# A change to a kernel

A Trainium2 kernel in raw Bass. Each change is traced through the code before it is run; then its result is given, and at the end why.

## The inputs

From the reference program:

~~~python
kernel_name = 'mk_gnn_preln_d4_gnn_r64_a08bd0'
~~~

The reference program's inputs, by name, type and shape:

~~~text
x: float32 [50000, 128]
src: int32 [12500]
dst: int32 [12500]
L0_gnn_W: float32 [128, 128]
L0_gnn_source_scorer: float32 [8, 1, 16]
L0_gnn_target_scorer: float32 [8, 1, 16]
L1_gnn_ctx: float32 [1, 64]
L1_gnn_W1: float32 [128, 128]
L1_gnn_b1: float32 [128]
L1_gnn_W2: float32 [128, 128]
L1_gnn_b2: float32 [128]
L1_gnn_Wg: float32 [64, 128]
L1_gnn_bg: float32 [128]
L1_gnn_Wb: float32 [64, 128]
L2_gnn_W_msg1: float32 [256, 128]
L2_gnn_b_msg1: float32 [128]
L2_gnn_W_msg2: float32 [128, 128]
L2_gnn_b_msg2: float32 [128]
L2_gnn_W_upd1: float32 [256, 128]
L2_gnn_b_upd1: float32 [128]
L2_gnn_W_upd2: float32 [128, 128]
L2_gnn_b_upd2: float32 [128]
L3_gnn_W1: float32 [128, 256]
L3_gnn_b1: float32 [256]
L3_gnn_W2: float32 [256, 128]
L3_gnn_b2: float32 [128]
~~~

## The kernel

This version passes the check below. Parts that the changes do not touch are left out, as marked.

~~~python
import concourse.bass as bass
from concourse import mybir
from contextlib import ExitStack, contextmanager
from collections import namedtuple
def gnn_four_layers(nc, T, out):
    f32, i32, bf16 = mybir.dt.float32, mybir.dt.int32, mybir.dt.bfloat16
    ALU = mybir.AluOpType
    ACT = mybir.ActivationFunctionType
    AX = mybir.AxisListType
    x_in, src_in, dst_in = T["x"], T["src"], T["dst"]
    N, D = x_in.shape
    E = src_in.shape[0]
    H, F = T["L0_gnn_source_scorer"].shape[0], T["L0_gnn_source_scorer"].shape[2]
    P = 125
    TG = 4
    GR = P * TG
    NT, NG = E // P, E // GR
    ND = N // GR
# ... lines 19 to 21 left out
    GW = D + 2 * H
    FW = H + D
    MW = D + H + 1
# ... lines 25 to 46 left out
    def rows(t):
# ... lines 48 to 57 left out
        gp.indirect_dma_start(dst, None, table, bass.IndirectOffsetOnAxis(index, 0), bounds_check=limit,
                              oob_is_err=False).then_inc(sem, 16)
    top = ExitStack()
    with top:
        def sb(name, shape, dt=f32, ctx=top):
            return ctx.enter_context(nc.sbuf_tensor(name, shape, dt))
# ... lines 64 to 83 left out
        w31 = sb("w31", [128, 2 * D])
        w32 = sb("w32", [128, 2, D])
# ... lines 86 to 88 left out
        b31_col = sb("b31_col", [128, 2])
# ... lines 90 to 98 left out
        dst_f = sb("dst_f", [128, NT])
# ... lines 100 to 105 left out
        psum = top.enter_context(nc.psum_tensor("psum", [128, 8, 512], f32))
        with phase() as ctx:
# ... lines 108 to 146 left out
            def _(sp):
                def load(dst, src):
                    n_w[0] += 16
                    sp.dma_start(dst, src).then_inc(s_w, 16)
# ... lines 151 to 212 left out
                def step(ins):
                    steps[0] += 1
                    ins.then_inc(s_v, 1)
                    v.wait_ge(s_v, steps[0])
# ... lines 217 to 271 left out
        C = 20
# ... lines 273 to 289 left out
        SL = 5
        SI = NG // SL
        assert NG % SL == 0 and ND % SL == 0
        def in_order(eng, turn, groups=NG):
            with eng.Fori(0, groups // SL) as i:
                for b in range(SL):
                    turn(i, b, SL * i + b)
        def staggered(eng, step, most, groups=NG, size=SL):
            def run(i, t, turn=None):
                def late(k):
                    c, b = divmod(t - k, size)
                    if turn is None or 0 <= size * (turn + c) + b < groups:
                        yield i + c, b, size * (i + c) + b
                step(late)
            whole = groups // size
            peeled = min(whole, -(-most // size))
            for turn in range(peeled):
                for t in range(size):
                    run(turn, t, turn)
            if whole > peeled:
                with eng.Fori(peeled, whole) as i:
                    for t in range(size):
                        run(i, t)
            for t in range(most):
                run(whole, t, whole)
        def reused(n):
            return n - SL + 1 + C
        def ln_stats(v, x, ln, s, k):
            for t in range(TG):
                last = v.bn_stats(ln.st[0:P, t, :], x[0:P, t, :])
# ... lines 320 to 322 left out
            for t in range(TG):
                last = v.bn_aggr(ln.mv[0:P, t, :], ln.st[0:P, t, :])
# ... lines 325 to 331 left out
        def ln_apply(v, x, ln, scale, xn, done):
            for t in range(TG):
                last = v.tensor_scalar(xn[0:P, t, :], x[0:P, t, :], ln.mv[0:P, t, 0:1], scale[0:P, t:t + 1],
# ... lines 335 to 337 left out
        def ln_apply_first(v, x, ln, xn, done, shifted):
            v.scalar_tensor_tensor(ln.shift[0:P, TV:TG], ln.mv[0:P, TV:TG, 0], -1.0, ln.rstd[0:P, TV:TG],
                                   ALU.mult, ALU.mult).then_inc(shifted, 1)
            for t in range(TV):
                last = v.tensor_scalar(xn[0:P, t, :], x[0:P, t, :], ln.mv[0:P, t, 0:1], ln.rstd[0:P, t:t + 1],
                                       ALU.subtract, ALU.mult)
            last.then_inc(done, 1)
        def ln_apply_rest(act, x, ln, xn, done):
            for t in range(TV, TG):
                last = act.activation(xn[0:P, t, :], x[0:P, t, :], ACT.Identity, bias=ln.shift[0:P, t:t + 1],
# ... lines 348 to 357 left out
        def transposes(pe, ps, x):
            for t in range(TG):
                last = pe.transpose(ps[:, t * P:(t + 1) * P], x[0:P, t, :], ident[0:P, 0:P])
            return last
        def rows_times(pe, ps, cols, w, start=True, stop=True):
            for t in range(TG):
                last = pe.matmul(ps[0:P, t * D:(t + 1) * D], cols[:, t * P:(t + 1) * P], w, start=start,
                                 stop=start or (stop and t == TG - 1))
            return last
        def bias_rows(pe, ps, which):
            pe.matmul(ps[0:P, :], ones3[:, 0:P], bias_parts[:, which, :], start=True, stop=False)
        def flat(x):
            return x.rearrange("p t d -> p (t d)")
        def bank(b):
            return psum[:, b, :]
        with phase() as ctx:
# ... lines 374 to 379 left out
            hT = sb("f_hT", [128, L, GR], ctx=ctx)
# ... lines 381 to 411 left out
                def step(late):
                    for i, b, n in late(2):
                        v.wait_ge(s.rstd, n + 1 + C)
                        v.wait_ge(s.tr, n + 1 - L + C)
                        ln_apply(v, xr[:, b], ln[b], ln[b].rstd, xn[:, b], s.xn)
                    for i, b, n in late(0):
                        v.wait_ge(d_x[b], landed(i))
                        ln_stats(v, xr[:, b], ln[b], s, n)
                staggered(v, step, 2, UNITS, L)
            @blk.tensor
            def _(pe):
                def step(late):
# ... lines 424 to 427 left out
                    for i, b, n in late(1):
# ... lines 429 to 431 left out
                        for h in range(4):
                            last = pe.matmul(psum[0:P, 2 + 2 * q + h // 2, h % 2 * 256:h % 2 * 256 + GW],
# ... lines 434 to 438 left out
            def _(act):
                def step(late):
# ... lines 441 to 444 left out
                    for i, b, n in late(1):
# ... lines 446 to 450 left out
                        ps = psum[0:P, 2 + 2 * q:4 + 2 * q, :].rearrange("p a (h c) -> p (a h) c", h=2)
# ... lines 452 to 495 left out
        def row_chain(prefix, src, groups, L, dst=None, taps=None, map_reads=False):
            with phase() as ctx:
                K = 3
                LAYERS = 2 if taps else 3
                KU = 2 if taps else 4
                R = 5
# ... lines 502 to 507 left out
                hT = sb(prefix + "_hT", [128, 2, GR], ctx=ctx)
# ... lines 509 to 610 left out
                def _(pe):
# ... lines 612 to 614 left out
                    with pe.Fori(0, NI) as i:
                        for t in range(PRODUCTS + 2):
                            if 0 <= t - 1 < PRODUCTS:
                                c = t - 1
                                pe.wait_ge(s.hT, row_of(i, c) + 1 + C)
                                for half, w in enumerate(W_COL[c // L]):
                                    pe.wait_ge(s.uT, col_of(i, c, half) - 1 + C)
                                    pe.matmul(col_bank(c, half)[:, 0:GR], w, hT[:, c % 2, :],
                                              start=True, stop=True).then_inc(s.u, 1)
                            if t < PRODUCTS:
                                pe.wait_ge(s.xn, norm_of(i, t) + 1 + C)
                                pe.wait_ge(s.xa, norm_of(i, t) + 1 + C)
                                pe.wait_ge(s.hT, row_of(i, t) - 1 + C)
                                transposes(pe, bank(t % 2), xn[:, t % L]).then_inc(s.tr, 1)
                            if t >= 2:
                                r, k = t - 2, (t - 2) // L
                                pe.wait_ge(s.uT, col_of(i, r, halves(r) - 1) + 1 + C)
                                if k == 0:
                                    pe.wait_ge(s.leaky, L * i + r + 1 + C)
                                pe.wait_ge(s.res, row_of(i, r) - 1 + C)
                                ps = bank(4 + r % 2)
                                bias_rows(pe, ps, BIAS[k])
                                for half, w in enumerate(W_ROW[k]):
                                    last = rows_times(pe, ps, uT[:, r % R, half], w, start=False,
                                                      stop=half == len(W_ROW[k]) - 1)
                                last.then_inc(s.rows, 1)
                                if taps and k == 0:
                                    pe.wait_ge(s.hid, L * i + r - 1 + C)
                                    for c in range(TG):
                                        last = pe.transpose(bank(6 + r % 2)[0:P, c * D:(c + 1) * D],
                                                            uT[:, r % R, 0, c * P:(c + 1) * P], ident[:, :])
                                    last.then_inc(s.htr, 1)
                @blk.scalar
                def _(act):
                    FUNC = ((ACT.Identity, b1_col), (ACT.Silu, bu1_col), (ACT.Relu, b31_col))
                    with act.Fori(0, NI) as i:
                        for t in range(-1, TASKS + 4):
                            if 0 <= t - 1 < PRODUCTS:
                                c = t - 1
                                f, bias = FUNC[c // L]
                                for half in range(halves(c)):
                                    act.wait_ge(s.u, col_of(i, c, half) + 1 + C)
                                    act.activation(uT[:, c % R, half, :], col_bank(c, half)[:, 0:GR],
                                                   f, bias=bias[:, half:half + 1]).then_inc(s.uT, 1)
                            if 0 <= t < PRODUCTS:
                                act.wait_ge(s.tr, row_of(i, t) + 1 + C)
                                act.activation(hT[:, t % 2, :], bank(t % 2)[:, 0:GR], ACT.Relu).then_inc(s.hT, 1)
# ... lines 662 to 667 left out
                            if taps and 0 <= t - 3 < L:
# ... lines 669 to 671 left out
                                act.activation(flat(hid[0:P, b]), bank(6 + b % 2)[0:P], ACT.Copy).then_inc(s.hid, 1)
# ... lines 673 to 676 left out
        row_chain("e", slots(xsrc_d), NG, 5, taps=[slots(xn0_src), slots(xn2_src), slots(xn3_src), slots(hid_src)],
                  map_reads=True)
        LAYERS = range(3)
        CHAIN = 2 * len(LAYERS)
        def node_chain(ctx, prefix, first, groups, banks):
# ... lines 682 to 684 left out
            hT = sb(prefix + "_hT", [128, len(LAYERS), GR], ctx=ctx)
            uT = sb(prefix + "_uT", [128, 4, GR], ctx=ctx)
            ln = [ln_buffers(ctx, f"{prefix}{k}", SL) for k in LAYERS]
            s = [counters(ctx, f"{prefix}{k}", "st mv var rstd order shift xn xa tr hT u uT leaky rows res") for k in LAYERS]
            d_x = dma_counters(ctx, prefix + "_x_loaded", SL)
            d_out = dma_counters(ctx, prefix + "_out_stored", SL)
            src, dst = rows(x_in), rows(out)
            W_COL = ((w1[:, :],), (wu1[:, 0, :],), (w31[:, 0:D], w31[:, D:2 * D]))
            W_ROW = ((w2g[:, :],), (wu2[:, :],), (w32[:, 0, :], w32[:, 1, :]))
            BIAS = (BIAS_OUT1, BIAS_U2, BIAS_32)
            FUNC = ((ACT.Identity, b1_col), (ACT.Silu, bu1_col), (ACT.Relu, b31_col))
            TR, COL, ROW = banks
            def rows_in(k, b):
                return xin[:, b] if k == 0 else res[:, b]
            def load(sp, i, b, n):
                sp.wait_ge(s[0].res, reused(n))
                move(sp, xin[:, b], src[n + first], d_x[b])
            def stored(sp):
                for b in range(SL):
                    sp.wait_ge(d_out[b], before(groups // SL))
            def begin(v):
                for k in LAYERS:
                    start(v, s[k])
                for one in (*d_x, *d_out):
                    v.sem_inc(one, DONE)
            def norms(v, late):
                for k in LAYERS:
                    for i, b, n in late(2 * k + 1):
                        v.wait_ge(s[k].rstd, n + 1 + C)
                        v.wait_ge(s[k].tr, n + C)
                        ln_apply_first(v, rows_in(k, b), ln[k][b], xn[:, k], s[k].xn, s[k].shift)
                for i, b, n in late(0):
                    v.wait_ge(d_x[b], landed(i))
                    ln_stats(v, xin[:, b], ln[0][b], s[0], n)
            def residuals(v, late):
                for k in LAYERS:
                    for i, b, n in late(2 * k + 2):
                        v.wait_ge(s[k].rows, n + 1 + C)
                        if k == 0:
                            v.wait_ge(d_out[b], before(i))
                        v.tensor_tensor(flat(res[0:P, b]), flat(rows_in(k, b)[0:P]), bank(ROW[k])[0:P],
                                        ALU.add).then_inc(s[k].res, 1)
                        if k + 1 < len(LAYERS):
                            v.wait_ge(s[k].res, n + 1 + C)
                            ln_stats(v, res[:, b], ln[k + 1][b], s[k + 1], n)
            def leaky(v, late):
                for i, b, n in late(1):
                    v.wait_ge(s[0].uT, n + 1 + C)
                    v.scalar_tensor_tensor(uT[:, 0, :], uT[:, 0, :], 0.2, uT[:, 0, :], ALU.mult, ALU.max).then_inc(s[0].leaky, 1)
            def powers(gp, late, lag=0):
                for k in LAYERS:
                    for i, b, n in late(2 * k + lag):
                        ln_power(gp, ln[k][b], s[k], n)
            def free(pe, late, uses, banks, me, counter):
                for u, (k, half, per_group) in enumerate(uses):
                    if banks[u] == banks[me]:
                        for i, b, n in late(2 * k + (1 if u < me else 2)):
                            pe.wait_ge(counter[k], per_group * n + half + 1 + C)
            TR_USES = [(k, 0, 1) for k in LAYERS]
            COL_USES = [(k, half, len(W_COL[k])) for k in LAYERS for half in range(len(W_COL[k]))]
            def products(pe, late):
                for k in LAYERS:
                    for i, b, n in late(2 * k + 1):
                        pe.wait_ge(s[k].xn, n + 1 + C)
                        pe.wait_ge(s[k].xa, n + 1 + C)
                        free(pe, late, TR_USES, TR, k, [one.hT for one in s])
                        transposes(pe, bank(TR[k]), xn[:, k]).then_inc(s[k].tr, 1)
                for u, (k, half, per_group) in enumerate(COL_USES):
                    for i, b, n in late(2 * k + 1):
                        pe.wait_ge(s[k].hT, n + 1 + C)
                        free(pe, late, COL_USES, COL, u, [one.uT for one in s])
                        pe.matmul(bank(COL[u])[:, 0:GR], W_COL[k][half], hT[:, k, :], start=True, stop=True).then_inc(s[k].u, 1)
                for k in LAYERS:
                    for i, b, n in late(2 * k + 1):
                        pe.wait_ge(s[k].uT, len(W_COL[k]) * (n + 1) + C)
                        if k == 0:
                            pe.wait_ge(s[0].leaky, n + 1 + C)
                        pe.wait_ge(s[k].res, n + C)
                        bias_rows(pe, bank(ROW[k]), BIAS[k])
                        for half, w in enumerate(W_ROW[k]):
                            last = rows_times(pe, bank(ROW[k]), uT[:, k + half], w, start=False,
                                              stop=half == len(W_ROW[k]) - 1)
                        last.then_inc(s[k].rows, 1)
            def evacuations(act, late):
                for k in LAYERS:
                    for i, b, n in late(2 * k + 1):
                        act.wait_ge(s[k].tr, n + 1 + C)
                        act.activation(hT[:, k, :], bank(TR[k])[:, 0:GR], ACT.Relu).then_inc(s[k].hT, 1)
                for u, (k, half, per_group) in enumerate(COL_USES):
                    for i, b, n in late(2 * k + 1):
                        f, bias = FUNC[k]
                        act.wait_ge(s[k].u, per_group * n + half + 1 + C)
                        act.activation(uT[:, k + half, :], bank(COL[u])[:, 0:GR], f, bias=bias[:, half:half + 1]).then_inc(s[k].uT, 1)
                for i, b, n in late(CHAIN):
                    act.wait_ge(s[2].res, n + 1 + C)
                    move(act, res[:, b], dst[n + first], d_out[b], store=True)
            def norms_rest(act, late):
                for k in LAYERS:
                    for i, b, n in late(2 * k):
                        act.wait_ge(s[k].shift, n + 1 + C)
# ... lines 785 to 795 stand in the diff
                in_order(sp, lambda i, b, n: chain.load(sp, i, b, n), groups)
                chain.stored(sp)
            @blk.vector
            def _(v):
                chain.begin(v)
                def step(late):
                    chain.norms(v, late)
                    chain.residuals(v, late)
                    chain.leaky(v, late)
                staggered(v, step, CHAIN, groups)
            @blk.gpsimd
            def _(gp):
                staggered(gp, lambda late: chain.powers(gp, late), CHAIN, groups)
            @blk.tensor
            def _(pe):
                staggered(pe, lambda late: chain.products(pe, late), CHAIN, groups)
            @blk.scalar
            def _(act):
                def step(late):
                    chain.evacuations(act, late)
                    chain.norms_rest(act, late)
                staggered(act, step, CHAIN, groups)
        def tiles(n):
            return bass.ds(TG * n, TG)
        def select(v, which, out, n):
            return v.tensor_tensor(out[0:P].rearrange("p (t q) -> p t q", q=P),
                                   dst_bc[0:P, bass.ds(GR * n, GR)].rearrange("p (t q) -> p t q", q=P),
                                   which[0:P, tiles(n)].unsqueeze(2).broadcast_to((P, TG, P)), ALU.is_equal)
        def run_sums(pe, ps, m, sel):
            for t in range(TG):
                last = pe.matmul(ps[:, t * P:(t + 1) * P], m[0:P, t, :], sel[0:P, t * P:(t + 1) * P],
                                 start=True, stop=True)
            return last
        def run_carry(v, ps, sums, s, b, n, tiles=range(TG)):
            for t in tiles:
                before_it = sums[:, b, t * P - 1:t * P] if t else sums[:, (b - 1) % SL, GR - 1:GR]
                v.wait_ge(s.sum, TG * n + t + 1 + C)
                v.scalar_tensor_tensor(sums[:, b, t * P:(t + 1) * P],
                                       same_bc[:, bass.ds(GR * n + t * P, P)], before_it,
                                       ps[:, t * P:(t + 1) * P], ALU.mult, ALU.add).then_inc(s.sum, 1)
        def stage_indices(gp, cur, which, s, n, k=1):
# ... lines 837 to 839 left out
        with phase() as ctx:
# ... lines 841 to 848 left out
            sel = sb("a_sel", [128, GR], ctx=ctx)
# ... lines 850 to 852 left out
            agg = sb("a_agg", [128, SL, TG, D], ctx=ctx)
            deg = sb("a_deg", [128, SL, TG], ctx=ctx)
            dv = sb("a_dv", [128, SL, TG], ctx=ctx)
            sc = sb("a_sc", [128, SL, TG], ctx=ctx)
            ln = ln_buffers(ctx, "a", SL)
            s = counters(ctx, "a", "cur order z zn ez el w msg ones sel selc tot1 totc rw agg x1 deg dv dvs dvl st mv var rstd sc g1n g1")
            d_fs = dma_counters(ctx, "a_fs", SL)
            d_fd = dma_counters(ctx, "a_fd", SL)
            d_xd = dma_counters(ctx, "a_xd", SL)
# ... lines 862 to 868 stand in the diff
                def step(late):
                    for i, b, n in late(0):
                        gp.wait_ge(s.msg, reused(n))
                        gp.sem_inc(s.order, 1)
                        gp.wait_ge(d_xd[b], 16 * TG * i + 16)
                        gp.sem_inc(s.order, 1)
                        stage_indices(gp, cur[0:P, b], slice(SRC, DST + 1), s, n)
                        for t in range(TG):
                            gather(gp, fs[0:P, b, t, :], feat_tab, cur[0:P, b, 0, t:t + 1], N - 1, d_fs[b])
# ... lines 878 to 883 left out
                    chain.powers(gp, late)
# ... lines 885 to 892 left out
                staggered(gp, step, CHAIN)
            @blk.vector
            def _(v):
# ... lines 896 to 901 left out
                chain.begin(v)
                def step(late):
                    chain.norms(v, late)
                    chain.residuals(v, late)
                    chain.leaky(v, late)
# ... lines 907 to 916 left out
                    for i, b, n in late(0):
                        v.wait_ge(s.tot1, TG * n + C)
                        select(v, dst_f, sel, n).then_inc(s.sel, 1)
                        select(v, carry_f, selc, n).then_inc(s.selc, 1)
# ... lines 921 to 939 left out
                    for i, b, n in late(1):
                        v.wait_ge(s.agg, n + 1 + C)
                        v.wait_ge(d_xd[b], 16 * TG * (i + 1) + 16)
                        v.tensor_tensor(flat(xd[0:P, b]), flat(xd[0:P, b]), flat(agg[0:P, b]), ALU.add).then_inc(s.x1, 1)
# ... lines 944 to 951 left out
                staggered(v, step, CHAIN)
            @blk.scalar
            def _(act):
                def step(late):
                    chain.evacuations(act, late)
# ... lines 957 to 959 left out
                    for i, b, n in late(4):
                        act.wait_ge(s.g1n, n + 1 + C)
                        act.activation(flat(agg[0:P, b]), flat(agg[0:P, b]), ACT.Relu).then_inc(s.g1, 1)
# ... lines 963 to 968 left out
                    chain.norms_rest(act, late)
                staggered(act, step, CHAIN)
            @blk.tensor
            def _(pe):
                def step(late):
                    chain.products(pe, late)
                    for i, b, n in late(0):
                        pe.wait_ge(s.sel, n + 1 + C)
                        pe.wait_ge(s.selc, n + 1 + C)
                        pe.wait_ge(s.msg, n + 1 + C)
                        for t in range(TG):
                            ps = bank(t % 2)[0:P, 0:MW]
                            pe.wait_ge(s.totc, TG * n + t - 1 + C)
                            pe.matmul(ps, sel[0:P, t * P:(t + 1) * P], msg[0:P, b, t, :], start=True, stop=False)
                            pe.wait_ge(s.totc, TG * n + t + C)
                            prev = tot[0:P, b, t - 1, :] if t else tot[0:P, (b - 1) % SL, TG - 1, :]
                            pe.matmul(ps, selc[0:P, t * P:(t + 1) * P], prev, start=False, stop=True).then_inc(s.tot1, 1)
                staggered(pe, step, CHAIN)
            @blk.sync
            def _(sp):
                def step(late):
                    for i, b, n in late(0):
                        chain.load(sp, i, b, n)
                    for i, b, n in late(4):
                        sp.wait_ge(s.g1, n + 1 + C)
                        move(sp, xd[:, b], x1v[n], d_x1[b], store=True)
                        move(sp, agg[:, b], t1v[n], d_g1[b], store=True)
                staggered(sp, step, 4)
                chain.stored(sp)
# ... lines 998 to 1000 left out
        def convolution(prefix, first, nb_view, self_view, over_tab, x_view, out_views):
            with phase() as ctx:
                hs = sb(prefix + "_hs", [128, SL, TG, D], ctx=ctx)
                gd = sb(prefix + "_gd", [128, SL, TG, D], ctx=ctx)
                xd = None if first else sb(prefix + "_xd", [128, SL, TG, D], ctx=ctx)
                m = sb(prefix + "_m", [128, SL, TG, D], ctx=ctx)
                sel = sb(prefix + "_sel", [128, SL, GR], ctx=ctx)
                sums = sb(prefix + "_sums", [128, SL, GR], ctx=ctx)
# ... lines 1009 to 1020 left out
                PS_OUT = SL
                blk = ctx.enter_context(nc.Block())
                @blk.sync
                def _(sp):
                    def turn(i, b, n):
                        sp.wait_ge(s.m, reused(n))
                        move(sp, hs[:, b], nb_view[n], d_hs[b])
                        move(sp, gd[:, b], self_view[n], d_gd[b])
                        if not first:
                            sp.wait_ge(s.u, TG * (n - SL + 1) + C)
                            move(sp, xd[:, b], x_view[n], d_xd[b])
# ... lines 1032 to 1034 left out
                    def step(late):
                        for i, b, n in late(0):
                            gp.wait_ge(d_hs[b], landed(i))
                            gp.sem_inc(s.order, 1)
                            stage_indices(gp, cur[0:P, b], SRC_SLOT, s, n)
                            for t in range(TG):
                                gather(gp, hs[0:P, b, t, :], over_tab, cur[0:P, b, t:t + 1], E - 1, d_ov[b])
                        if not first:
                            for i, b, n in late(5):
                                ln_power(gp, ln[b], s, n)
# ... lines 1045 to 1096 left out
                    def step(late):
                        for i, b, n in late(0):
                            pe.wait_ge(s.sel, n + 1 + C)
                            pe.wait_ge(s.m, n + 1 + C)
                            pe.wait_ge(s.sum, TG * (n - SL + 1) + 1 + C)
                            run_sums(pe, bank(b), m[:, b], sel[:, b]).then_inc(s.ps, 1)
                        for i, b, n in late(2):
                            pe.wait_ge(s.sum, TG * (n + 1) + 1 + C)
                            pe.wait_ge(s.u, TG * n + C)
                            rows_times(pe, bank(PS_OUT), sums[:, b], w1[:, :] if first else w2g[:, :]).then_inc(s.rows, 1)
                    staggered(pe, step, 2)
                @blk.scalar
                def _(act):
                    def turn(i, b, n):
                        if first:
                            act.wait_ge(s.leaky, n + 1 + C)
                            act.wait_ge(s.dl, n + 1 + C)
                            act.wait_ge(d_o[b], before(i))
                            for t in range(TG):
                                last = act.activation(o[0:P, b, t, :], u[0:P, b, t, :], ACT.Copy,
                                                      scale=dl[0:P, b, t:t + 1])
                            last.then_inc(s.o, 1)
                        act.wait_ge(s.o, n + 1 + C)
                        move(act, o[:, b], out_views[0][n], d_o[b], store=True)
                        if not first:
                            move(act, u[:, b], out_views[1][n], d_u[b], store=True)
# ... lines 1123 to 1127 left out
        def message_layer():
            with phase() as ctx:
                hs = sb("m_hs", [128, SL, TG, D], ctx=ctx)
# ... lines 1131 to 1137 left out
                sel = sb("m_sel", [128, SL, GR], ctx=ctx)
                sums = sb("m_sums", [128, SL, GR], ctx=ctx)
                sc = sb("m_sc", [128, SL, TG], ctx=ctx)
                ln = ln_buffers(ctx, "m", SL)
                s = counters(ctx, "m", "cur order trs sT trd dT u v rows m sel ps sum u2 w rows2 x st mv var rstd sc gn g")
# ... lines 1143 to 1149 left out
                PS_S, PS_D, PS_U, PS_MSG, PS_SUM, PS_U2, PS_UPD = range(7)
                blk = ctx.enter_context(nc.Block())
                @blk.sync
                def _(sp):
                    def step(late):
                        for i, b, n in late(0):
                            sp.wait_ge(s.trs, reused(n))
                            move(sp, hs[:, b], hsv[n], d_hs[b])
                        for i, b, n in late(2):
                            sp.wait_ge(d_x3[b], before(i))
                            move(sp, xd[:, b], xdv[n], d_xd[b])
                    staggered(sp, step, 2)
                @blk.gpsimd
                def _(gp):
                    def step(late):
                        for i, b, n in late(0):
                            gp.wait_ge(d_hs[b], landed(i))
                            gp.sem_inc(s.order, 1)
                            gp.wait_ge(s.trd, reused(n))
                            gp.sem_inc(s.order, 1)
                            stage_indices(gp, cur[0:P, b], slice(SRC_SLOT, DST_SLOT + 1), s, n)
                            for t in range(TG):
                                gather(gp, hs[0:P, b, t, :], tab3, cur[0:P, b, 0, t:t + 1], E - 1, d_ov[b])
                            for t in range(TG):
                                gather(gp, hd[0:P, b, t, :], tab3, cur[0:P, b, 1, t:t + 1], E - 1, d_hd[b])
                        for i, b, n in late(4):
                            ln_power(gp, ln[b], s, n)
                    staggered(gp, step, 4)
                @blk.vector
                def _(v):
                    start(v, s, d_hs, d_xd, d_x3, d_g)
                    v.memset(sums[:, :, :], 0.0).then_inc(s.sum, 1)
                    v.wait_ge(s.sum, 1 + C)
                    def step(late):
# ... lines 1184 to 1188 left out
                        for i, b, n in late(0):
                            v.wait_ge(s.ps, reused(n))
                            select(v, dst_f, sel[:, b], n).then_inc(s.sel, 1)
                        for i, b, n in late(1):
                            v.wait_ge(s.rows, n + 1 + C)
                            v.wait_ge(d_g[b], before(i))
                            v.tensor_copy(flat(m[0:P, b]), bank(PS_MSG)[0:P]).then_inc(s.m, 1)
                        for i, b, n in late(2):
                            v.wait_ge(s.rows2, n + 1 + C)
                            v.wait_ge(d_xd[b], landed(i))
                            v.tensor_tensor(flat(xd[0:P, b]), flat(xd[0:P, b]), bank(PS_UPD)[0:P], ALU.add).then_inc(s.x, 1)
                        for i, b, n in late(1):
                            v.wait_ge(s.ps, n + 1 + C)
                            run_carry(v, bank(PS_SUM), sums, s, b, n)
# ... lines 1203 to 1205 left out
                    staggered(v, step, 5)
                @blk.tensor
                def _(pe):
                    def step(late):
                        for i, b, n in late(2):
# ... lines 1211 to 1213 left out
                            pe.matmul(bank(PS_U2)[:, 0:GR], wu1[:, 1, :], sums[:, b, :], start=False, stop=True).then_inc(s.u2, 1)
                        for i, b, n in late(1):
# ... lines 1216 to 1218 left out
                            rows_times(pe, bank(PS_MSG), vT[:, b], wm2[:, :], start=False).then_inc(s.rows, 1)
                        for i, b, n in late(2):
# ... lines 1221 to 1223 left out
                            rows_times(pe, bank(PS_UPD), vT[:, b], wu2[:, :], start=False).then_inc(s.rows2, 1)
                        for i, b, n in late(1):
                            pe.wait_ge(s.sel, n + 1 + C)
                            pe.wait_ge(s.m, n + 1 + C)
                            pe.wait_ge(s.sum, TG * n + 1 + C)
                            run_sums(pe, bank(PS_SUM), m[:, b], sel[:, b]).then_inc(s.ps, 1)
                        for i, b, n in late(0):
# ... lines 1231 to 1233 left out
                            transposes(pe, bank(PS_S), hs[:, b]).then_inc(s.trs, 1)
# ... lines 1235 to 1242 left out
                    staggered(pe, step, 2)
                @blk.scalar
                def _(act):
                    def step(late):
                        for i, b, n in late(5):
                            act.wait_ge(s.gn, n + 1 + C)
                            act.activation(flat(m[0:P, b]), flat(m[0:P, b]), ACT.Relu).then_inc(s.g, 1)
                        for i, b, n in late(2):
                            act.wait_ge(s.u2, n + 1 + C)
                            act.activation(vT[:, b, :], bank(PS_U2)[:, 0:GR], ACT.Silu, bias=bu1_col[:, 0:1]).then_inc(s.w, 1)
                        for i, b, n in late(0):
                            act.wait_ge(s.trs, n + 1 + C)
                            act.activation(sT[:, b, :], bank(PS_S)[:, 0:GR], ACT.Relu).then_inc(s.sT, 1)
                            act.wait_ge(s.trd, n + 1 + C)
                            act.activation(dT[:, b, :], bank(PS_D)[:, 0:GR], ACT.Relu).then_inc(s.dT, 1)
                            act.wait_ge(s.u, n + 1 + C)
                            act.activation(vT[:, b, :], bank(PS_U)[:, 0:GR], ACT.Silu, bias=bm1_col[:, 0:1]).then_inc(s.v, 1)
# ... lines 1260 to 1263 left out
                    staggered(act, step, 5)
                    for b in range(SL):
                        act.wait_ge(d_g[b], before(SI))
                        act.wait_ge(d_x3[b], before(SI))
        def isomorphism_layer():
            with phase() as ctx:
                hs = sb("g_hs", [128, SL, TG, D], ctx=ctx)
                gd = sb("g_gd", [128, SL, TG, D], ctx=ctx)
# ... lines 1272 to 1281 stand in the diff
                d_xd = dma_counters(ctx, "g_xd", SL)
# ... lines 1283 to 1299 stand in the diff
                        for i, b, n in late(0):
                            gp.wait_ge(d_hs[b], landed(i))
                            gp.sem_inc(s.order, 1)
# ... lines 1303 to 1308 stand in the diff
                            gp.tensor_copy(at[0:P, b], idx[0:P, LAST, tiles(n)]).then_inc(s.at, 1)
                            gp.wait_ge(s.at, n + 1 + C)
                            gp.sem_inc(s.order, 1)
                            gp.wait_ge(s.x, n + 1 + C)
                            gp.sem_inc(s.order, 1)
                            for t in range(TG):
                                gp.indirect_dma_start(out, bass.IndirectOffsetOnAxis(at[0:P, b, t:t + 1], 0),
                                                      xd[0:P, b, t, :], None, bounds_check=N - 1,
# ... lines 1317 to 1323 stand in the diff
                def _(v):
# ... lines 1325 to 1338 stand in the diff
                        for i, b, n in late(1):
# ... lines 1340 to 1377 stand in the diff
        isomorphism_layer()
_INS = ['x', 'src', 'dst', 'L0_gnn_W', 'L0_gnn_source_scorer', 'L0_gnn_target_scorer', 'L1_gnn_ctx', 'L1_gnn_W1',
        'L1_gnn_b1', 'L1_gnn_W2', 'L1_gnn_b2', 'L1_gnn_Wg', 'L1_gnn_bg', 'L1_gnn_Wb', 'L2_gnn_W_msg1',
        'L2_gnn_b_msg1', 'L2_gnn_W_msg2', 'L2_gnn_b_msg2', 'L2_gnn_W_upd1', 'L2_gnn_b_upd1', 'L2_gnn_W_upd2',
        'L2_gnn_b_upd2', 'L3_gnn_W1', 'L3_gnn_b1', 'L3_gnn_W2', 'L3_gnn_b2']
def kernel(**inputs):
    import numpy as _np
    import concourse.bacc as _bacc
    from concourse import mybir as _mybir
# ... lines 1387 to 1394 left out
    out = nc.dram_tensor("out_x", shape, _mybir.dt.float32, kind="ExternalOutput").ap()
# ... lines 1396 to 1398 left out
~~~

## The check

Each version is built for the chip and then run in the instruction-level simulator with its race detector on. The run must end, and the outputs must be finite and agree with the reference within bounds. A version can fail by a data race, a semaphore race, a deadlock, NaN or inf, wrong values, a read of memory that it has not written, or a refusal by the build. The simulator fills memory that was never written with NaN and refuses most reads of bytes that still belong to an earlier tile.

## Change 1, to the kernel above

~~~diff
--- before.py
+++ after.py
@@ -785,11 +785,10 @@
                         ln_apply_rest(act, rows_in(k, b), ln[k][b], xn[:, k], s[k].xa)
             Chain = namedtuple("Chain", "load stored begin norms residuals leaky powers products evacuations norms_rest")
             return Chain(load, stored, begin, norms, residuals, leaky, powers, products, evacuations, norms_rest)
-        GROUPS_A = (0, NG)
-        GROUPS_ALONE = (NG, ND)
+        WITH_ATTENTION, WITH_ISOMORPHISM, ALONE = 0, NG, 2 * NG
         with phase() as ctx:
-            groups = GROUPS_ALONE[1] - GROUPS_ALONE[0]
-            chain = node_chain(ctx, "n", GROUPS_ALONE[0], groups, banks=((0, 1, 0), (2, 3, 2, 3), (4, 5, 6)))
+            groups = ND - ALONE
+            chain = node_chain(ctx, "n", ALONE, groups, banks=((0, 1, 0), (2, 3, 2, 3), (4, 5, 6)))
             blk = ctx.enter_context(nc.Block())
             @blk.sync
             def _(sp):
@@ -862,7 +861,7 @@
             d_x1 = dma_counters(ctx, "a_x1_stored", SL)
             d_g1 = dma_counters(ctx, "a_g1_stored", SL)
             x1v, t1v = slots(x1_dst), slots(tab1)
-            chain = node_chain(ctx, "o", GROUPS_A[0], NG, banks=((2, 3, 2), (4, 4, 4, 4), (5, 6, 7)))
+            chain = node_chain(ctx, "o", WITH_ATTENTION, NG, banks=((2, 2, 2), (3, 4, 3, 4), (5, 6, 7)))
             blk = ctx.enter_context(nc.Block())
             @blk.gpsimd
             def _(gp):
@@ -1272,10 +1271,10 @@
                 xd = sb("g_xd", [128, SL, TG, D], ctx=ctx)
                 cur = sb("g_cur", [128, SL, TG], i32, ctx=ctx)
                 at = sb("g_at", [128, SL, TG], i32, ctx=ctx)
-                m = sb("g_m", [128, SL, TG, D], ctx=ctx)
-                sel = sb("g_sel", [128, SL, GR], ctx=ctx)
+                m = sb("g_m", [128, TG, D], ctx=ctx)
+                sel = sb("g_sel", [128, GR], ctx=ctx)
                 sums = sb("g_sums", [128, SL, GR], ctx=ctx)
-                hT = sb("g_hT", [128, SL, 2, GR], ctx=ctx)
+                hT = sb("g_hT", [128, 2, GR], ctx=ctx)
                 s = counters(ctx, "g", "cur at order sel m ps sum u h rows x")
                 d_hs = dma_counters(ctx, "g_hs", SL)
                 d_gd = dma_counters(ctx, "g_gd", SL)
@@ -1283,17 +1282,20 @@
                 d_ov = dma_counters(ctx, "g_ov", SL)
                 d_out = dma_counters(ctx, "g_out", SL)
                 hsv, xdv, gdv = slots(xn3_src), slots(x3_dst), slots(tab4)
-                PS_SUM, PS_H, PS_OUT = 0, 2, 4
+                PS_SUM, PS_H, PS_OUT = range(3)
+                chain = node_chain(ctx, "p", WITH_ISOMORPHISM, NG, banks=((3, 3, 3), (4, 4, 4, 4), (5, 6, 7)))
                 blk = ctx.enter_context(nc.Block())
                 @blk.sync
                 def _(sp):
                     def turn(i, b, n):
+                        chain.load(sp, i, b, n)
                         sp.wait_ge(s.m, reused(n))
                         move(sp, hs[:, b], hsv[n], d_hs[b])
                         move(sp, gd[:, b], gdv[n], d_gd[b])
                         sp.wait_ge(d_out[b], 16 * TG * i + 16)
                         move(sp, xd[:, b], xdv[n], d_xd[b])
                     in_order(sp, turn)
+                    chain.stored(sp)
                 @blk.gpsimd
                 def _(gp):
                     def step(late):
@@ -1303,6 +1305,7 @@
                             stage_indices(gp, cur[0:P, b], SRC_SLOT, s, n)
                             for t in range(TG):
                                 gather(gp, hs[0:P, b, t, :], tab4, cur[0:P, b, t:t + 1], E - 1, d_ov[b])
+                        chain.powers(gp, late)
                         for i, b, n in late(3):
                             gp.wait_ge(d_out[b], 16 * TG * i + 16)
                             gp.sem_inc(s.order, 1)
@@ -1317,7 +1320,7 @@
                                                       oob_is_err=False).then_inc(d_out[b], 16)
                     for b in range(SL):
                         count_one(gp, xd[0:P, b, 0, :], tab4, d_out[b])
-                    staggered(gp, step, 3)
+                    staggered(gp, step, CHAIN)
                     for b in range(SL):
                         gp.wait_ge(d_out[b], 16 * TG * SI + 16)
                 @blk.vector
@@ -1325,14 +1328,18 @@
                     start(v, s, d_hs, d_gd, d_xd)
                     v.memset(sums[:, :, :], 0.0).then_inc(s.sum, 1)
                     v.wait_ge(s.sum, 1 + C)
+                    chain.begin(v)
                     def step(late):
+                        chain.norms(v, late)
+                        chain.residuals(v, late)
+                        chain.leaky(v, late)
                         for i, b, n in late(0):
-                            v.wait_ge(s.ps, reused(n))
-                            select(v, dst_f, sel[:, b], n).then_inc(s.sel, 1)
+                            v.wait_ge(s.ps, n + C)
+                            select(v, dst_f, sel, n).then_inc(s.sel, 1)
                             v.wait_ge(d_hs[b], landed(i))
                             v.wait_ge(d_gd[b], landed(i))
                             v.wait_ge(d_ov[b], 16 * TG * (i + 1))
-                            v.scalar_tensor_tensor(flat(m[0:P, b]), flat(hs[0:P, b]), 0.0, flat(gd[0:P, b]),
+                            v.scalar_tensor_tensor(flat(m[0:P]), flat(hs[0:P, b]), 0.0, flat(gd[0:P, b]),
                                                    ALU.max, ALU.add).then_inc(s.m, 1)
                             v.wait_ge(s.ps, n + 1 + C)
                             run_carry(v, bank(PS_SUM), sums, s, b, n)
@@ -1340,38 +1347,42 @@
                             v.wait_ge(s.rows, n + 1 + C)
                             v.wait_ge(d_xd[b], landed(i))
                             v.tensor_tensor(flat(xd[0:P, b]), flat(xd[0:P, b]), bank(PS_OUT)[0:P], ALU.add).then_inc(s.x, 1)
-                    staggered(v, step, 1)
+                    staggered(v, step, CHAIN)
                 @blk.tensor
                 def _(pe):
                     def step(late):
+                        chain.products(pe, late)
                         for i, b, n in late(1):
                             pe.wait_ge(s.sum, TG * (n + 1) + 1 + C)
                             for half in range(2):
-                                pe.wait_ge(s.h, 2 * n + half - 1 + C)
-                                pe.matmul(bank(PS_H + half)[:, 0:GR], w31[:, half * D:(half + 1) * D], sums[:, b, :],
+                                pe.wait_ge(s.h, 2 * n + half + C)
+                                pe.matmul(bank(PS_H)[:, 0:GR], w31[:, half * D:(half + 1) * D], sums[:, b, :],
                                           start=True, stop=True).then_inc(s.u, 1)
                         for i, b, n in late(0):
                             pe.wait_ge(s.sel, n + 1 + C)
                             pe.wait_ge(s.m, n + 1 + C)
                             pe.wait_ge(s.sum, TG * n + 1 + C)
-                            run_sums(pe, bank(PS_SUM), m[:, b], sel[:, b]).then_inc(s.ps, 1)
+                            run_sums(pe, bank(PS_SUM), m, sel).then_inc(s.ps, 1)
                         for i, b, n in late(1):
                             pe.wait_ge(s.x, n + C)
                             bias_rows(pe, bank(PS_OUT), BIAS_32)
                             for half in range(2):
                                 pe.wait_ge(s.h, 2 * n + half + 1 + C)
-                                last = rows_times(pe, bank(PS_OUT), hT[:, b, half], w32[:, half, :], start=False, stop=half == 1)
+                                last = rows_times(pe, bank(PS_OUT), hT[:, half], w32[:, half, :], start=False, stop=half == 1)
                             last.then_inc(s.rows, 1)
-                    staggered(pe, step, 1)
+                    staggered(pe, step, CHAIN)
                 @blk.scalar
                 def _(act):
-                    def turn(i, b, n):
-                        for half in range(2):
-                            act.wait_ge(s.rows, reused(n))
-                            act.wait_ge(s.u, 2 * n + half + 1 + C)
-                            act.activation(hT[:, b, half, :], bank(PS_H + half)[:, 0:GR], ACT.Relu,
-                                           bias=b31_col[:, half:half + 1]).then_inc(s.h, 1)
-                    in_order(act, turn)
+                    def step(late):
+                        chain.evacuations(act, late)
+                        for i, b, n in late(1):
+                            act.wait_ge(s.rows, n + C)
+                            for half in range(2):
+                                act.wait_ge(s.u, 2 * n + half + 1 + C)
+                                act.activation(hT[:, half, :], bank(PS_H)[:, 0:GR], ACT.Relu,
+                                               bias=b31_col[:, half:half + 1]).then_inc(s.h, 1)
+                        chain.norms_rest(act, late)
+                    staggered(act, step, CHAIN)
         convolution("c", True, slots(xn0_src), slots(tab1), tab1, None, [slots(tab2)])
         convolution("d", False, slots(hid_src), slots(tab2), tab2, slots(x1_dst), [slots(tab3), slots(x2_dst)])
         message_layer()
~~~

### Trace

1. The diff, hunk by hunk.
- Node ranges: the first phase "n" now does groups 2*NG to ND, "o" does 0 to NG, and "p" will do NG to 2*NG.
- Attention chain "o": `banks=((2, 2, 2), (3, 4, 3, 4), (5, 6, 7))` replaces ((2,3,2),(4,4,4,4),(5,6,7)).
- Isomorphism buffers: `m`, `sel` and `hT` lose their SL slots.
- Isomorphism PSUM: PS_SUM, PS_H, PS_OUT become 0, 1, 2, and chain "p" takes banks 3 to 7.
- sync: `chain.load` first in each turn, and `chain.stored` at the end.
- gpsimd: `chain.powers` between the gathers and the scatter, with the tail raised from 3 to CHAIN = 6.
- vector: chain work first; the wait becomes `s.ps, n + C`.
- tensor: chain products first; one PS_H bank; the wait becomes `s.h, 2 * n + half + C`.
- scalar: `turn` becomes `step`, including the chain's stores to `dst = rows(out)`.

2. Are the attention banks safe? TR is 2 for all three layers. `free` for layer 1 waits hT of layer 0 in the same step and of layers 1 and 2 for their previous group. COL bank 3 holds u0 (k=0) and u2 (k=2, half 0); bank 4 holds u1 and u3. For u2, `free` waits uT[0] through its late(1) group, and its own previous group at 2*n+0+1. The attention sums use `bank(t % 2)`, so 0 and 1. Some attention lines are left out, but the printed uses stay disjoint.

3. Are the isomorphism banks safe? 0, 1, 2 against 3, (4), 5, 6, 7: no overlap. All four COL uses share bank 4; u3 waits uT[2] at 2*n+0+1, which ScalarE posts after reading half 0. Each sharer has a wait on the evacuation.

4. Single `sel` and `m`. At n=0, `v.wait_ge(s.ps, 0 + C)` passes on the start value. At n=1 it needs 1+C, posted by the last `run_sums` matmul of group 0, after which neither operand is in use. At a middle n=7 it needs 7+C, so group 6 is finished. The PE reads group n only after `s.sel, n + 1 + C` and `s.m, n + 1 + C`. Closed by the tightened wait.

5. Single PS_H and `hT`. Group n, half 0: the matmul waits s.h at 2n+C, so both halves of group n-1 are evacuated. Half 1 waits 2n+1+C, so half 0 of this group is evacuated. ScalarE writes `hT` after `s.rows, n + C`, so the row products of n-1 have read both halves. PS_OUT is rewritten after `s.x, n + C`. These hold from n=0 to NG-1.

6. The sums slot: `run_carry` of group n writes slot n%5, last read by the PE for n-5 or as the carry neighbour. VectorE waits `s.ps, n + 1 + C` first; the PE issues that `run_sums` after the H matmuls of n-1. The Trainium skill says MATMULs complete in program order, so those older reads are over.

7. Does the merged order deadlock? Step t on the PE: products, H of t-1, run_sums of t, rows of t-1. Vector step t: norms, residuals, leaky, select/m/carry of t, then x of t-1. Products need xn and leaky from the same vector step, both ahead of the vector's own wait on s.ps. Rows of t-1 need s.h, which ScalarE gives before `norms_rest`. `norms_rest` uses late(2k) and waits for the shift that vector makes at late(2k+1), one step on. ScalarE therefore sits at the end of step t until vector starts t+1; everything vector needs from ScalarE in step t stands before that point. gpsimd gathers t first, then powers of groups whose stats vector makes at the head of step t. The scatter at late(3) needs s.x from late(1). No cycle appears.

8. sync at n=5: the load waits s[0].res at `reused(5)` = 1+C, i.e. residual 0, made in step 2. Then s.m for group 0, then d_out of the scatter of group 0 made in step 3. All lie behind step 5.

9. Space: removed slots are m 4*2048, sel 4*2000 and hT 4*4000 bytes (with D = 128, as TG*D fills a 512-column bank), about 32 KB. Added: chain hT 6000, uT 8000, xn, xin, res and norms, about 42 KB plus. The net growth is modest; no total can be formed from the printed lines.

10. DRAM `out`. Who writes it in the isomorphism phase? The existing writer is `gp.indirect_dma_start(out, bass.IndirectOffsetOnAxis(at[0:P, b, t:t + 1], 0), xd...)`, rows by index up to N-1. The new writer is ScalarE's `move(act, res[:, b], dst[n + first], d_out[b], store=True)` with first = NG, rows NG*GR to 2*NG*GR-1. Before the change all chain stores belonged to phases "n" and "o", each drained by `chain.stored(sp)` before the isomorphism layer, so the scatter always came last on a row.

11. Does anything order the two now? The scatter waits its own d_out[b], s.at and s.x. s.x follows s.rows and d_xd. None is the chain's d_out. The chain's store waits only s[2].res. The two `d_out` names are different counters: one from `node_chain`, one from `dma_counters(ctx, "g_out", SL)`. `chain.stored(sp)` waits at the end on the sync queue, too late to hold the scatter.

12. Does the indirect order of residuals help? `v.wait_ge(d_out[b], before(i))` proves that slot's store of an earlier turn before a later residual, so a late scatter may be ordered after some early stores. It does nothing for the others: the scatter of edge group 0 is in step 3, while the chain's first store is at late(6), and its last, of node group 2*NG-1, only in step NG+5. An early scatter to one of these rows has the store behind it or beside it, unwaited.

13. Can the rows coincide? `at` comes from `idx[0:P, LAST, ...]`, bounded by N-1, and carries the node row whose final value is in `xd`. The lines that fill LAST and the drawn dst are left out. Nothing printed keeps destinations out of the middle node range, and the scatter's bound admits N rows. With destinations spread over N, some must fall there. The Trainium skill states that nothing orders DMAs across the engines and that the completion semaphore is the author's only order.

14. Consequence besides the race: a store landing after the scatter leaves the no-edge result in a node that has edges, which would be wrong values. The unordered write pair is met first.

15. Weighing: banks, single-slot buffers, counters and step order all close. The open place is the write-write pair on `out` between ScalarE's plain stores and gpsimd's scatters, two queues with no shared semaphore. Destinations restricted outside those rows would spare it. The forecast is a data race, with wrong values as the runner-up should the detector not follow indirect writes.

Verdict before the run: it fails with a data race (chance of passing: 20 in 100).

### Result

The version failed with a data race.

~~~text
RaceCondition: Single-core race (core 0)
WRITE(out_x) without proper synchronization with prior op WRITE(out_x) that updates g_out1 to 144, but this WRITE only waited on g_out1 >= 80 since its last clear or decrement (1254 increments before that are not counted). Both are SDMA packets (numbered per (queue, engine) ring, over the whole run, in the order their producers registered them): prior is packet #1178 on SWDGE queue 0 (qPoolDynamic) engine 5; current is packets on HWDGE queue of Activation (qActDynamicHW) engines 0,1,2,3,4,5,6,7,8,9,10,11,12,13,14,15 (#606 on engine 0): different DMA queues, and nothing but a waited semaphore o [cut]
Prior Instruction I-16956 :  PL DMACopy out=[dt.float32@out_x_set:[[128, 50000], [1, 128]]] in=[dt.float32@g_xd_set+896:[[2560, 125], [1, 128]], dt.int32@g_at_set+7:[[20, 125], [1, 1]], R[Pool_val_49999_16954]] queue=qPoolDynamic mode=Copy oob_is_err=False cce_op=AluOpType.bypass single_packet=False ant_dge_precooked=False  update:S[g_out1]+=16
Current Instruction I-20809 : ACT DMACopy wait:S[p2_res]>=24 out=[dt.float32@out_x_set+1792000:[[512, 112], [1, 512]]] in=[dt.float32@p_res_set+1536:[[2560, 112], [1, 512]]] queue=qActDynamicHW mode=Copy oob_is_err=True cce_op=AluOpType.bypass single_packet=False ant_dge_precooked=True  update:S[p_out_stored3]+=16
~~~

## Trying a fix

Step 11 found it. The message's prior write is the scatter of group 6 on `g_out1`. Its current write is ScalarE's store of chain "p", group 3, gated by `p2_res` >= 24. The repair must put every scatter after every chain store, whatever rows the indices hold.

~~~diff
--- before.py
+++ after.py
@@ -1271,10 +1271,9 @@
                 xd = sb("g_xd", [128, SL, TG, D], ctx=ctx)
                 cur = sb("g_cur", [128, SL, TG], i32, ctx=ctx)
-                at = sb("g_at", [128, SL, TG], i32, ctx=ctx)
                 m = sb("g_m", [128, TG, D], ctx=ctx)
                 sel = sb("g_sel", [128, GR], ctx=ctx)
                 sums = sb("g_sums", [128, SL, GR], ctx=ctx)
                 hT = sb("g_hT", [128, 2, GR], ctx=ctx)
-                s = counters(ctx, "g", "cur at order sel m ps sum u h rows x")
+                s = counters(ctx, "g", "cur order sel m ps sum u h rows x")
                 d_hs = dma_counters(ctx, "g_hs", SL)
                 d_gd = dma_counters(ctx, "g_gd", SL)
@@ -1293,5 +1292,5 @@
                         move(sp, hs[:, b], hsv[n], d_hs[b])
                         move(sp, gd[:, b], gdv[n], d_gd[b])
-                        sp.wait_ge(d_out[b], 16 * TG * i + 16)
+                        sp.wait_ge(d_out[b], before(i))
                         move(sp, xd[:, b], xdv[n], d_xd[b])
                     in_order(sp, turn)
@@ -1307,24 +1306,8 @@
                                 gather(gp, hs[0:P, b, t, :], tab4, cur[0:P, b, t:t + 1], E - 1, d_ov[b])
                         chain.powers(gp, late)
-                        for i, b, n in late(3):
-                            gp.wait_ge(d_out[b], 16 * TG * i + 16)
-                            gp.sem_inc(s.order, 1)
-                            gp.tensor_copy(at[0:P, b], idx[0:P, LAST, tiles(n)]).then_inc(s.at, 1)
-                            gp.wait_ge(s.at, n + 1 + C)
-                            gp.sem_inc(s.order, 1)
-                            gp.wait_ge(s.x, n + 1 + C)
-                            gp.sem_inc(s.order, 1)
-                            for t in range(TG):
-                                gp.indirect_dma_start(out, bass.IndirectOffsetOnAxis(at[0:P, b, t:t + 1], 0),
-                                                      xd[0:P, b, t, :], None, bounds_check=N - 1,
-                                                      oob_is_err=False).then_inc(d_out[b], 16)
-                    for b in range(SL):
-                        count_one(gp, xd[0:P, b, 0, :], tab4, d_out[b])
                     staggered(gp, step, CHAIN)
-                    for b in range(SL):
-                        gp.wait_ge(d_out[b], 16 * TG * SI + 16)
                 @blk.vector
                 def _(v):
-                    start(v, s, d_hs, d_gd, d_xd)
+                    start(v, s, d_hs, d_gd, d_xd, d_out)
                     v.memset(sums[:, :, :], 0.0).then_inc(s.sum, 1)
                     v.wait_ge(s.sum, 1 + C)
@@ -1382,10 +1365,53 @@
                                 act.activation(hT[:, half, :], bank(PS_H)[:, 0:GR], ACT.Relu,
                                                bias=b31_col[:, half:half + 1]).then_inc(s.h, 1)
+                        for i, b, n in late(2):
+                            act.wait_ge(s.x, n + 1 + C)
+                            move(act, xd[:, b], xdv[n], d_out[b], store=True)
                         chain.norms_rest(act, late)
                     staggered(act, step, CHAIN)
+                    for b in range(SL):
+                        act.wait_ge(d_out[b], before(SI))
+        def scatter_last():
+            with phase() as ctx:
+                xd = sb("fin_xd", [128, NG, TG, D], ctx=ctx)
+                at = sb("fin_at", [128, NT], i32, ctx=ctx)
+                s = counters(ctx, "fin", "order at")
+                d_xd = dma_counters(ctx, "fin_xd", SL)
+                d_out = dma_counters(ctx, "fin_out", SL)
+                xdv = slots(x3_dst)
+                blk = ctx.enter_context(nc.Block())
+                @blk.sync
+                def _(sp):
+                    sp.wait_ge(s.at, C)
+                    for n in range(NG):
+                        move(sp, xd[:, n], xdv[n], d_xd[n % SL])
+                @blk.vector
+                def _(v):
+                    start(v, s, d_xd)
+                @blk.gpsimd
+                def _(gp):
+                    for b in range(SL):
+                        gp.wait_ge(d_xd[b], before(SI))
+                        gp.sem_inc(s.order, 1)
+                    gp.tensor_copy(at[0:P, :], idx[0:P, LAST, 0:NT]).then_inc(s.at, 1)
+                    gp.wait_ge(s.at, 1 + C)
+                    gp.sem_inc(s.order, 1)
+                    for n in range(NG):
+                        i, b = divmod(n, SL)
+                        if i:
+                            gp.wait_ge(d_out[b], 16 * TG * i)
+                            gp.sem_inc(s.order, 1)
+                        for t in range(TG):
+                            c = TG * n + t
+                            gp.indirect_dma_start(out, bass.IndirectOffsetOnAxis(at[0:P, c:c + 1], 0),
+                                                  xd[0:P, n, t, :], None, bounds_check=N - 1,
+                                                  oob_is_err=False).then_inc(d_out[b], 16)
+                    for b in range(SL):
+                        gp.wait_ge(d_out[b], 16 * TG * SI)
         convolution("c", True, slots(xn0_src), slots(tab1), tab1, None, [slots(tab2)])
         convolution("d", False, slots(hid_src), slots(tab2), tab2, slots(x1_dst), [slots(tab3), slots(x2_dst)])
         message_layer()
         isomorphism_layer()
+        scatter_last()
 _INS = ['x', 'src', 'dst', 'L0_gnn_W', 'L0_gnn_source_scorer', 'L0_gnn_target_scorer', 'L1_gnn_ctx', 'L1_gnn_W1',
         'L1_gnn_b1', 'L1_gnn_W2', 'L1_gnn_b2', 'L1_gnn_Wg', 'L1_gnn_bg', 'L1_gnn_Wb', 'L2_gnn_W_msg1',
~~~

The isomorphism phase now writes `xd` back to `x3_dst`, and `scatter_last` runs after `chain.stored(sp)`, so no scatter can overlap or precede a chain store. Chain "p" stays in its phase. New risks are the left-out `start`, `move` and `phase`, an SBUF tile of 51,200 bytes per partition without the isomorphism buffers beside it, and faults in later steps that the race hid. The printed waits cover slot reuse, so a pass is likely. Chance of passing: 77 in 100.

The patched version passed the check.

The run confirms that the reported race is gone and that the left-out helpers `phase`, `start` and `move`, which the patch had to trust, carry the new phase; the patched version was not run on a chip. The patch cures the fault for any destination rows. It gives up the overlap of the scatters with the isomorphism phase and adds a write-back to `x3_dst` and a reload.

## Why change 1 failed

When two queues write the same row of `out` and one result must survive, the surviving write has to be ordered after the other's completion. For two DMA writes issued on different queues, the Trainium skill's page "DMA: Bandwidth & Descriptors" gives the waited completion semaphore as the order that an author has. Before the change, `chain.stored(sp)` ended phases "n" and "o" before the isomorphism phase began. On a chip, harm needs a destination in rows 12500 to 24999; there a later plain store would replace the edge result.

The trace in hindsight. Steps 10 and 11 decided it: two writers of `out`, separate counters, and neither writer's own waits name the other's counter.

Step 12, "has the store behind it or beside it, unwaited", is false for older turns: the reported store was already ordered after `g_out1` >= 80, so edge group 1's scatter was covered. The path is likely the sync queue's `d_out` wait, which step 8 had named, ahead of later loads that VectorE waits for before the `s[2].res` that the store needs. Step 15, "two queues with no shared semaphore", is false in the same way; that indirect wait existed but fell short of 144.

Step 13 rested on left-out index lines. The message gives the scatter's output as all 50000 rows, yet chain "p" group 0's earlier store, which no printed wait orders after edge group 2's scatter, was not reported. The check therefore likely goes by the rows that the indices name, and some did coincide. Step 14's wrong values were not observed, since the race stopped the run first; the patched version orders each such pair with the scatter last.

To carry over. When a change lets two writers of one tensor run in the same phase and their rows can coincide, find which write must land last. Then check that it is ordered, directly or through other waits, after the full completion count of every earlier write that can touch its rows.
